# A change to a kernel

A Trainium2 kernel in raw Bass. Each change is traced through the code before it is run; then its result is given, and at the end why.

## The inputs

From the reference program:

~~~python
kernel_name = 'mk_gnn_resnorm_d1_gnn_r64_184bc8'
_drawn_inputs = setup_inputs
def setup_inputs(seed: int=0):
    np.random.seed(seed)
    _w = jnp.asarray
    def _rec_inputs():
        import jax
        import jax.numpy as jnp
        _gk = jax.random.key(seed)
        x = -0.0003713 + 1 * jax.random.normal(jax.random.fold_in(_gk, 1), (50000, 256), jnp.float32)
        src = jax.random.randint(jax.random.fold_in(_gk, 2), (25000,), 0, 50000, jnp.int32)
        dst = jnp.minimum((50000 * jax.random.uniform(jax.random.fold_in(_gk, 3), (25000,)) ** 2.0).astype(jnp.int32), 49999)
        _o = jnp.argsort(dst, stable=True)
        src = src[_o]
        dst = dst[_o]
        return (x, src, dst)
    x, src, dst = _rec_inputs()
    def _L0_gnn_setup():
        import jax, jax.numpy as jnp
        import numpy as np
        N = 50000
        E = 500000
        D = 256
        key = jax.random.key(seed)
        ks = jax.random.split(key, 12)
        s = 0.02
        x = jax.random.normal(ks[0], (N, D), dtype=jnp.float32)
        edge_index = jax.random.randint(ks[1], (2, E), 0, N, dtype=jnp.int64)
        W1 = jax.random.normal(ks[2], (D, 2 * D), dtype=jnp.float32) * s
        b1 = jax.random.normal(ks[3], (D,), dtype=jnp.float32) * s
        W2 = jax.random.normal(ks[4], (D, D), dtype=jnp.float32) * s
        b2 = jax.random.normal(ks[5], (D,), dtype=jnp.float32) * s
        w_ih = jax.random.normal(ks[6], (3 * D, D), dtype=jnp.float32) * s
        w_hh = jax.random.normal(ks[7], (3 * D, D), dtype=jnp.float32) * s
        b_ih = jax.random.normal(ks[8], (3 * D,), dtype=jnp.float32) * s
        b_hh = jax.random.normal(ks[9], (3 * D,), dtype=jnp.float32) * s
        gamma = jnp.ones((D,), dtype=jnp.float32)
        beta = jnp.zeros((D,), dtype=jnp.float32)
        return {'x': x, 'edge_index': edge_index, 'W1': W1, 'b1': b1, 'W2': W2, 'b2': b2, 'w_ih': w_ih, 'w_hh': w_hh, 'b_ih': b_ih, 'b_hh': b_hh, 'gamma': gamma, 'beta': beta}
    _L0_gnn_all = _L0_gnn_setup()
    _L0_gnn_in = {k: v for k, v in _L0_gnn_all.items() if k in ('W1', 'b1', 'W2', 'b2', 'w_ih', 'w_hh', 'b_ih', 'b_hh', 'gamma', 'beta')}
    del _L0_gnn_all
    return {'x': x, 'src': src, 'dst': dst, 'L0_gnn_W1': _L0_gnn_in['W1'], 'L0_gnn_b1': _L0_gnn_in['b1'], 'L0_gnn_W2': _L0_gnn_in['W2'], 'L0_gnn_b2': _L0_gnn_in['b2'], 'L0_gnn_w_ih': _L0_gnn_in['w_ih'], 'L0_gnn_w_hh': _L0_gnn_in['w_hh'], 'L0_gnn_b_ih': _L0_gnn_in['b_ih'], 'L0_gnn_b_hh': _L0_gnn_in['b_hh'], 'L0_gnn_gamma': _L0_gnn_in['gamma'], 'L0_gnn_beta': _L0_gnn_in['beta']}
def setup_inputs(seed=0):
    import zlib
    import numpy as np
    out = dict(_drawn_inputs(seed))
    spreads = {'L0_gnn_gamma': (1.0, 0.2), 'L0_gnn_beta': (0.0, 0.1)}
    factors = {'L0_gnn_W1': 7.12,
     'L0_gnn_b1': 8.0,
     'L0_gnn_W2': 6.92,
     'L0_gnn_b2': 8.0,
     'L0_gnn_w_ih': 6.696,
     'L0_gnn_b_ih': 5.35,
     'L0_gnn_b_hh': 8.0}
    for name, (base, spread) in spreads.items():
        noise = np.random.default_rng([zlib.crc32(name.encode()), seed]).standard_normal(out[name].shape)
        drawn = base * np.exp(spread * noise) if base else spread * noise
        out[name] = jnp.asarray(drawn.astype(out[name].dtype))
    for name, factor in factors.items():
        out[name] = (out[name] * factor).astype(out[name].dtype)
    return out
~~~

## The kernel

This version passes the check below. Parts that the changes do not touch are left out, as marked.

~~~python
from contextlib import ExitStack
import numpy as np
import concourse.bass as bass
from concourse import mybir
P = 128
D = 256
KC = D // P
NODES = 50000
EDGES = 25000
BLOCKS = 392
PAIRS = BLOCKS // 2
NODES_PAD = BLOCKS * P
TILES = 196
EDGES_PAD = TILES * P
EU = 4
QU = 4
TURNS = PAIRS // QU
BROWS = 34
CNT = D
LOC = D + 2
SUMMED = D + 2
HALF = D + 4
ROW = 2 * HALF
# ... lines 24 to 27 left out
EPS_CNT = 1e-8
C_IDENT, C_LOWER, C_UPTO, C_IOTA = 0, P, 2 * P, 3 * P
C_BLOCK = 4 * P
C_CODE = C_BLOCK + BLOCKS
C_PART = C_CODE + TILES
# ... lines 33 to 36 left out
def constants():
# ... lines 38 to 43 left out
    c[:, C_BLOCK:C_BLOCK + BLOCKS] = np.arange(BLOCKS)[None, :]
    t = np.arange(TILES)[None, :]
    c[:, C_CODE:C_CODE + TILES] = (1024 + i[:, None] * T_LOW + t % T_LOW) * 2.0 ** (t // T_LOW - 24)
    c[:, C_PART] = i + 1
# ... lines 48 to 51 left out
def gnn_layer(nc, x, xt, src, dst, w1t, b1, w2, b2, wiht, whht, bih, bhh, gamma, beta, consts, out):
# ... lines 53 to 56 left out
    with ctx:
        def sb(name, shape, dt=f32, until=ctx):
            return until.enter_context(nc.sbuf_tensor(name, shape, dt))
        def sem(name):
            return ctx.enter_context(nc.semaphore(name))
        def sems(name, n):
# ... lines 63 to 68 stand in the diff
        upto = sb("upto", [P, P], fp16)
        iota = sb("iota", [P, P], fp16)
        blocks = sb("blocks", [P, BLOCKS], fp16)
        iota1 = sb("iota1", [P, P])
# ... lines 73 to 77 left out
        slot_row = sb("slot_row", [P, BLOCKS], i32)
        slot_used = sb("slot_used", [P, BLOCKS])
        wxh, wxl = sb("wxh", [P, KC, 3 * D], f32r), sb("wxl", [P, KC, 3 * D], f32r)
        wsh, wsl = sb("wsh", [P, KC, 3 * D], f32r), sb("wsl", [P, KC, 3 * D], f32r)
        bias = sb("bias", [P, 4 * D], f32r)
        ones = sb("ones", [P, P], f32r)
# ... lines 84 to 87 left out
        msg = sb("msg", [P, EU, ROW], f32r)
        ohb = sb("ohb", [P, 2, BLOCKS], fp16)
        rank = sb("rank", [P, 2])
        oha = sb("oha", [P, 2, P], fp16)
        mg = sb("mg", [P, QU, 2, ROW], f32r)
        oh = sb("oh", [P, QU, 2, P], f32r)
        hasrow = sb("hasrow", [P, QU, 2, P], f32r)
        halves = sb("halves", [P, 2])
        top, levf, levi = sb("top", [P, 1]), sb("levf", [1, 1]), sb("levi", [1, 1], i32)
# ... lines 97 to 103 stand in the diff
        w1h, w1l = (sb(n, [P, 2 * KC, D], f32r, until=early) for n in ("w1h", "w1l"))
        stage = sb("stage", [P, 2 * KC, D], until=early)
        bias1, bias1h = (sb(n, [P, D], f32r, until=early) for n in ("bias1", "bias1h"))
        xsrc, xdst = (sb(n, [P, XE, D], until=early) for n in ("xsrc", "xdst"))
        eh, el = (sb(n, [P, 2, 2 * KC * P], f32r, until=early) for n in ("eh", "el"))
        sil = sb("sil", [P, 2, D], until=early)
        w2s, b2s = sb("w2s", [P, KC, D], until=early), sb("b2s", [P, KC, BROWS], until=early)
        brow = sb("brow", [1, 3 * D + 3 * D + D], until=early)
        picked = sb("picked", [P, BLOCKS], fp16, until=early)
        wih, whh = (sb(n, [P, KC, 3 * D], until=early) for n in ("wih", "whh"))
        biash = sb("biash", [BROWS, 4 * D], f32r, until=early)
# ... lines 115 to 124 stand in the diff
        zd, xn = sb("zd", [P, 2, 2 * D]), sb("xn", [P, 2, 2 * D])
        st1, ag1 = sb("st1", [P, QU, 2, 6]), sb("ag1", [P, QU, 2, 2])
        st2, ag2 = sb("st2", [P, QU, 2, 6]), sb("ag2", [P, QU, 2, 2])
        ve1, ve2, rs1, rs2, nmr = (sb(n, [P, QU, 2]) for n in ("ve1", "ve2", "rs1", "rs2", "nmr"))
        tg, uu, yy = sb("tg", [P, 2, 2 * D]), sb("uu", [P, QU, 2 * D]), sb("yy", [P, QU, 2 * D])
        pairs_of_banks = [ctx.enter_context(nc.psum_tensor(f"banks{i}", [P, 2, 512], f32)) for i in range(4)]
# ... lines 131 to 137 stand in the diff
            sem("cst_ready"), sem("w_split"), sem("setup_mm"), sem("setup_cp"), sem("idx_ready"))
        w1_hi, b1_mm, b1_hi, w_hi = sem("w1_hi"), sem("b1_mm"), sem("b1_hi"), sem("w_hi")
        has_zero, node_ready = sem("has_zero"), sem("node_ready")
        got_src, got_dst, e_stored = sems("got_src", XE), sems("got_dst", XE), sems("e_stored", EU)
        e_xt, e_hi, e_lo, e_mm, e_msg, e_loc = (sem(n) for n in ("e_xt", "e_hi", "e_lo", "e_mm", "e_msg", "e_loc"))
        e_mh, e_ml = sem("e_mh"), sem("e_ml")
        e_oh, e_cum, e_rank, e_one, e_tab = (sem(n) for n in ("e_oh", "e_cum", "e_rank", "e_one", "e_tab"))
        idx_now = sem("idx_now")
        pool_passed, dve_passed, sp_passed = sem("pool_passed"), sem("dve_passed"), sem("sp_passed")
        t_step, tab_ready = sem("t_step"), sem("tab_ready")
        lv_top, lv_row, lv_ready = sem("lv_top"), sem("lv_row"), sem("lv_ready")
# ... lines 149 to 156 stand in the diff
            if not isinstance(value, int) or value > 0:
                eng.wait_ge(s, value)
        def need_apart(eng, passed, s, value):
            need(eng, s, value)
            eng.sem_inc(passed)
        def uses(j, slots, u):
            return j // slots if isinstance(j, int) else (j - u) // slots
        def node_turns(eng, parts, first, last):
            def step(q, u):
                for part, lag in parts:
                    if not isinstance(q, int) or 0 <= q + lag < PAIRS:
                        part(q + lag, (u + lag) % QU)
            head = QU * (-(min(lag for _, lag in parts) // QU) + 1)
            tail = PAIRS - QU * -(-max(lag for _, lag in parts) // QU)
            for q in range(first, head):
                step(q, q % QU)
            with eng.Fori(head // QU, tail // QU) as g:
                for u in range(QU):
                    step(g * QU + u, u)
            for q in range(tail, PAIRS + last):
                step(q, q % QU)
# ... lines 178 to 184 left out
        def _(sp):
            loads = [(srci[:, :], src.rearrange("(p t) -> p t", p=P)),
                     (dsti[:, :], dst.rearrange("(p t) -> p t", p=P)), (cst[:, :], consts)]
            for (a, b), done in zip(loads, (ld_e, ld_e, ld_c)):
                sp.dma_start(a, b).then_inc(done, 16)
            sp.dma_start(stage[:, :, :], w1t.rearrange("(k p) n -> p k n", p=P)).then_inc(ld_w1, 16)
            sp.dma_start(brow[:, 6 * D:7 * D], b1.rearrange("(a n) -> a n", a=1)).then_inc(ld_w1, 16)
            more = [(wih[:, :, :], wiht.rearrange("(k p) n -> p k n", p=P)),
# ... lines 193 to 196 left out
                    (gammab[:, :], gamma.rearrange("(a n) -> a n", a=1).to_broadcast([P, D])),
                    (betab[:, 0:D], beta.rearrange("(a n) -> a n", a=1).to_broadcast([P, D])),
                    (betab[:, D:2 * D], beta.rearrange("(a n) -> a n", a=1).to_broadcast([P, D]))]
            for k in range(KC):
                for c in range(2):
                    more.append((b2s[:, k, c:c + 1], b2[k * P:(k + 1) * P].rearrange("(p a) -> p a", a=1)))
            for a, b in more:
                sp.dma_start(a, b).then_inc(ld_w, 16)
            assert len(more) == W_LOADS
            def store_messages(t, u):
                sp.wait_ge(e_ml, t + 1)
                sp.wait_ge(e_loc, t + 1)
                sp.dma_start(messages[bass.ds(t * P, P), :], msg[:, u, :].bitcast(f32)).then_inc(e_stored[u], 16)
            for u in range(EU):
                store_messages(u, u)
            with sp.Fori(1, TILES // EU) as g:
                for u in range(EU):
                    store_messages(g * EU + u, u)
# ... lines 215 to 221 stand in the diff
                with sp.Fori(0, n_levels) as lv:
                    with sp.Fori(0, BLOCKS) as b:
                        n = lv * BLOCKS + b
# ... lines 225 to 230 stand in the diff
            out_pairs = out.rearrange("(r h) d -> r (h d)", h=2)
            def load_x(q, u):
                need(sp, S["n_xl"], q - QU + 1)
                sp.dma_start(xts[:, u, :], xt[bass.ds(q * P, P), :]).then_inc(got_xt[u], 16)
                need(sp, S["n_diff"], q - QU + 1)
                need(sp, S["n_xb"], q - QU + 1)
                sp.dma_start(xs[:, u, :], x_pairs[bass.ds(q * P, P), :]).then_inc(got_x[u], 16)
            def store_y(q, u):
                sp.wait_ge(S["n_y"], q + 1)
                sp.dma_start(out_pairs[bass.ds(q * P, P), :], yy[:, u, :]).then_inc(n_stored[u], 16)
            edges_done(sp)
            sp.wait_ge(tab_ready, 1)
            node_turns(sp, ((load_x, 3), (store_y, -5)), first=-3, last=5)
            for s in range(QU):
                sp.wait_ge(n_stored[s], 16 * TURNS)
        def gather(dst_tile, table, rows, done, bound=None):
            nc.gpsimd.indirect_dma_start(
                out=dst_tile, out_offset=None, in_=rows,
# ... lines 249 to 251 left out
        def _(pool):
            last_row = pool.to_reg(EDGES_PAD - 1)
            nc.gpsimd.memset(msg[:, :, 0:HALF].bitcast(f32), 1.0).then_inc(cst_ready, 1)
            nc.gpsimd.memset(msg[:, :, HALF:ROW].bitcast(f32), 0.0).then_inc(cst_ready, 1)
            pool.wait_ge(ld_e, 32)
            def gather_edges(t0, turn_no, side):
# ... lines 258 to 260 left out
                nc.gpsimd.tensor_copy(src_now[:, side, :], srci[:, bass.ds(t0, EU)]).then_inc(idx_now, 1)
                nc.gpsimd.tensor_copy(dst_now[:, side, :], dsti[:, bass.ds(t0, EU)]).then_inc(idx_now, 1)
# ... lines 263 to 269 left out
            nc.gpsimd.memset(mg[:, :, :, :].bitcast(f32), 0.0).then_inc(node_ready, 1)
            nc.gpsimd.memset(halves[:, :], -0.5).then_inc(node_ready, 1)
            nc.gpsimd.memset(hasrow[:, :, :, :].bitcast(f32), 0.0).then_inc(has_zero, 1)
# ... lines 273 to 276 left out
            nc.gpsimd.memset(hasrow[32:BROWS, :, :, :].bitcast(f32), 1.0).then_inc(node_ready, 1)
# ... lines 278 to 284 left out
            pool.wait_ge(tab_ready, 1)
            def node_stage(summed):
                def copy_rows(q, u):
                    need(pool, S["n_oh"], q - QU + 2)
                    nc.gpsimd.tensor_copy(rows_now[:, 2 * u:2 * u + 4], slot_row[:, bass.ds(2 * q, 4)])\
                        .then_inc(idx_now, 1)
                    pool.wait_ge(idx_now, 2 * E_TURNS + 1 + (q // 2 if isinstance(q, int) else (q - u) // 2 + u // 2))
                def gather_rows(q, u):
                    if u % 2 == 0 and not summed:
                        copy_rows(q, u)
                    for h in range(2):
# ... lines 296 to 302 stand in the diff
                def x_lo(q, u):
                    pool.wait_ge(S["n_xh"], q + 1)
                    need(pool, S["n_mm"], q - QU + 1)
                    nc.gpsimd.tensor_tensor(out=xl[:, u, :], in0=xts[:, u, :], in1=xh[:, u, :].bitcast(f32),
                                            op=ALU.subtract).then_inc(S["n_xl"], 1)
                def add_beta(q, u):
                    need(pool, S["n_u"], q - QU + 1)
                    pool.wait_ge(got_x[u], 16 * (uses(q, QU, u) + 1))
                    nc.gpsimd.tensor_tensor(out=xb[:, u, :], in0=xs[:, u, :], in1=betab[:, :], op=ALU.add)\
                        .then_inc(S["n_xb"], 1)
                def subtract_n(q, u):
                    need(pool, S["n_zd"], q - QU + 1)
                    pool.wait_ge(S["n_tanh"], q + 1)
                    nc.gpsimd.tensor_tensor(out=diff[:, u, :], in0=xs[:, u, :], in1=nt[:, u, :], op=ALU.subtract)\
                        .then_inc(S["n_diff"], 1)
                def inv_std(q, u, var, ve, free, rs, done):
                    pool.wait_ge(var, q + 1)
                    need(pool, free, q - QU + 1)
                    nc.gpsimd.tensor_tensor(out=rs[:, u, :], in0=ve[:, u, :], in1=halves[:, :], op=ALU.pow)\
                        .then_inc(done, 1)
                def inv_std1(q, u):
# ... lines 324 to 330 stand in the diff
            n_levels = pool.value_load(levels[0:1, 0:1], min_val=1, max_val=TILES)
            with pool.If(n_levels > 1):
                with pool.Fori(0, n_levels) as lv:
                    with pool.Fori(0, BLOCKS) as b:
                        n = lv * BLOCKS + b
                        pool.wait_ge(v_rows, lv + 1)
                        pool.wait_ge(v_sum, n + 1)
                        nc.gpsimd.tensor_copy(rows_now[:, 0:1], slot_row[:, bass.ds(b, 1)]).then_inc(v_idx, 1)
                        need_apart(pool, pool_passed, v_idx, n + 1)
                        gather(mg[:, 0, 0, :].bitcast(f32), rows_now[:, 0:1], messages, v_got, last_row)
                pool.wait_ge(v_done, 1)
                pool.wait_ge(tab_ready, 2)
# ... lines 343 to 346 left out
        def _(act):
            def edge_hi(t, u):
                act.wait_ge(e_xt, t + 1)
                need(act, e_mm, t - 1)
                nc.scalar.activation(eh[:, u % 2, :], pe_t[:, u % 2, :], ACT.Copy).then_inc(e_hi, 1)
# ... lines 352 to 355 left out
            def edge_message_hi(t, u):
                act.wait_ge(e_msg, t + 1)
                need(act, e_stored[u], 16 * uses(t, EU, u))
                nc.scalar.activation(msg[:, u, 0:D], sil[:, u % 2, :], ACT.Copy).then_inc(e_mh, 1)
            act.wait_ge(ld_w1, 32)
            nc.scalar.activation(w1h[:, :, :], stage[:, :, :], ACT.Copy).then_inc(w1_hi, 1)
# ... lines 362 to 377 left out
            def gates(q, u):
                act.wait_ge(S["n_mm0"], q + 1)
                need(act, S["n_zd"], q - QU + 1)
                nc.scalar.activation(rz[:, u, 0, :], pn_rz[:, 0, :], ACT.Sigmoid).then_inc(S["n_rz0"], 1)
                act.wait_ge(S["n_mm"], q + 1)
                nc.scalar.activation(rz[:, u, 1, :], pn_rz[:, 1, :], ACT.Sigmoid).then_inc(S["n_rz"], 1)
            def x_hi(q, u):
                act.wait_ge(got_xt[u], 16 * (uses(q, QU, u) + 1))
                need(act, S["n_mm"], q - QU + 1)
                nc.scalar.activation(xh[:, u, :], xts[:, u, :], ACT.Copy).then_inc(S["n_xh"], 1)
# ... lines 388 to 406 stand in the diff
                nc.scalar.activation(nt[:, u, :], npre[:, u % 2, :], ACT.Tanh).then_inc(S["n_tanh"], 1)
            def last_norm(q, u):
                act.wait_ge(S["n_nmr"], q + 1)
                need(act, n_stored[u], 16 * uses(q, QU, u))
                for h in range(2):
                    last = nc.scalar.activation(yy[:, u, h * D:(h + 1) * D], uu[:, u, h * D:(h + 1) * D],
                                                ACT.Identity, bias=nmr[:, u, h:h + 1], scale=rs2[:, u, h:h + 1])
                last.then_inc(S["n_y"], 1)
            act.wait_ge(ld_w, 16 * W_LOADS)
            act.wait_ge(node_ready, 5)
            nc.scalar.activation(wxh[:, :, :], whh[:, :, :], ACT.Copy).then_inc(w_hi, 1)
            for k in range(KC):
                act.wait_ge(setup_mm, k + 1)
                for c, (n0, n1) in enumerate(((0, 2 * D), (2 * D, 3 * D))):
                    nc.scalar.activation(wsh[:, k, n0:n1], p_wc[k][:, c, 0:n1 - n0], ACT.Copy).then_inc(w_hi, 1)
            act.wait_ge(setup_mm, KC + 1)
            for c in range(2):
# ... lines 424 to 430 stand in the diff
            dve.wait_ge(ld_e, 32)
            dve.wait_ge(ld_c, 16)
            steps = [
                lambda: nc.vector.tensor_copy(lower[:, :], cst[:, C_LOWER:C_LOWER + P]),
                lambda: nc.vector.tensor_copy(upto[:, :], cst[:, C_UPTO:C_UPTO + P]),
                lambda: nc.vector.tensor_copy(iota[:, :], cst[:, C_IOTA:C_IOTA + P]),
                lambda: nc.vector.tensor_copy(blocks[:, :], cst[:, C_BLOCK:C_BLOCK + BLOCKS]),
                lambda: nc.vector.tensor_scalar(iota1[:, :], cst[:, C_IOTA:C_IOTA + P], 1.0, None, ALU.add),
# ... lines 439 to 441 left out
                lambda: nc.vector.memset(ones[:, :].bitcast(f32), 1.0),
# ... lines 443 to 451 left out
            nc.vector.scalar_tensor_tensor(out=blkf[:, :], in0=pairf[:, :], scalar=2.0, in1=parityf[:, :],
                                           op0=ALU.mult, op1=ALU.add).then_inc(idx_ready, 1)
            nc.vector.tensor_scalar(locf[:, :], loci[:, :], 1.0, None, ALU.add).then_inc(idx_ready, 1)
# ... lines 455 to 461 left out
            nc.vector.scalar_tensor_tensor(out=bias1[0:2, :], in0=bias1h[0:2, :].bitcast(f32),
                                           scalar=cst[0:2, C_LO1:C_LO1 + 1], in1=pe_m[0:2, 0, 0:D],
                                           op0=ALU.mult, op1=ALU.add).then_inc(w_split, 1)
            dve.wait_ge(cst_ready, 2)
            dve.wait_ge(idx_ready, N_IDX)
            def edge_lo(t, u):
                dve.wait_ge(e_hi, t + 1)
                need(dve, e_mm, t - 1)
                nc.vector.tensor_tensor(el[:, u % 2, :], pe_t[:, u % 2, :], eh[:, u % 2, :].bitcast(f32),
                                        ALU.subtract).then_inc(e_lo, 1)
# ... lines 472 to 475 left out
            def edge_local(t, u):
                need(dve, e_stored[u], 16 * uses(t, EU, u))
                nc.vector.tensor_copy(msg[:, u, LOC:LOC + 1], locf[:, bass.ds(t, 1)]).then_inc(e_loc, 1)
            def edge_message_lo(t, u):
                dve.wait_ge(e_mh, t + 1)
                nc.vector.tensor_tensor(msg[:, u, HALF:HALF + D], sil[:, u % 2, :], msg[:, u, 0:D].bitcast(f32),
                                        ALU.subtract).then_inc(e_ml, 1)
# ... lines 483 to 487 left out
            def edge_slot(t, u):
# ... lines 489 to 491 left out
                nc.vector.tensor_scalar(oha[:, u % 2, :], iota[:, :], r, cst[:, bass.ds(C_CODE + t, 1)],
                                        ALU.is_equal, ALU.mult).then_inc(e_one, 1)
                nc.vector.tensor_copy(ranks[:, bass.ds(t, 1)], r).then_inc(e_one, 1)
# ... lines 495 to 513 left out
            def make_table(step, n, done):
                code = p_tab[:, 0:BLOCKS].bitcast(i32)
                high, low, place_ = (slot_bits[:, k, :] for k in range(3))
                empty, first, row, summed = (slot_parts[:, k, :] for k in range(4))
                nc.vector.tensor_scalar(slot_used[:, :], p_tab[:, 0:BLOCKS], 0.0, None, ALU.is_gt).then_inc(step, 1)
                nc.vector.tensor_scalar(empty, p_tab[:, 0:BLOCKS], 0.0, EMPTY, ALU.is_equal, ALU.mult).then_inc(step, 1)
# ... lines 520 to 527 left out
                nc.vector.scalar_tensor_tensor(out=row, in0=low, scalar=float(P), in1=place_,
                                               op0=ALU.mult, op1=ALU.add).then_inc(step, 1)
                dve.wait_ge(step, n + 7)
                nc.vector.tensor_tensor(summed, first, row, ALU.add).then_inc(step, 1)
                dve.wait_ge(step, n + 8)
                nc.vector.tensor_tensor(slot_row[:, :], summed, empty, ALU.add).then_inc(done, 1)
# ... lines 534 to 541 left out
            nc.vector.tensor_scalar(levi[:, :], levf[:, :], float(P), None, ALU.add).then_inc(lv_top, 1)
# ... lines 543 to 545 left out
            nc.vector.tensor_tensor(wxl[:, :, :], whh[:, :, :], wxh[:, :, :].bitcast(f32), ALU.subtract)\
                .then_inc(setup_cp, 1)
            for k in range(KC):
                for c, (n0, n1) in enumerate(((0, 2 * D), (2 * D, 3 * D))):
                    dve.wait_ge(w_hi, 2 + 2 * k + c)
                    nc.vector.tensor_tensor(wsl[:, k, n0:n1], p_wc[k][:, c, 0:n1 - n0], wsh[:, k, n0:n1].bitcast(f32),
                                            ALU.subtract).then_inc(setup_cp, 1)
            for c in range(2):
                dve.wait_ge(w_hi, 2 + 2 * KC + c)
                nc.vector.scalar_tensor_tensor(
                    out=bias[0:BROWS, c * 2 * D:(c + 1) * 2 * D], in0=biash[:, c * 2 * D:(c + 1) * 2 * D].bitcast(f32),
                    scalar=cst[0:BROWS, C_LO4:C_LO4 + 1], in1=p_bias[0:BROWS, c, :],
                    op0=ALU.mult, op1=ALU.add).then_inc(setup_cp, 1)
            dve.wait_ge(lv_ready, 1)
# ... lines 560 to 567 stand in the diff
                        nc.vector.tensor_scalar(ohb[:, 0, :], blocks[:, :], blkf[:, bass.ds(t, 1)], None,
                                                ALU.is_equal).then_inc(v_oh, 1)
                        nc.vector.tensor_scalar(oha[:, 0, :], iota[:, :], ranks[:, bass.ds(t, 1)],
                                                cst[:, bass.ds(C_CODE + t, 1)], ALU.is_equal, ALU.mult)\
# ... lines 572 to 574 left out
                    nc.vector.tensor_scalar(ranks[:, :], ranks[:, :], float(-P), None, ALU.add).then_inc(v_step, 1)
                    need_apart(dve, dve_passed, v_step, (lv + 1) * (TABLE_STEPS + 1))
                    with dve.Fori(0, BLOCKS) as b:
                        n = lv * BLOCKS + b
                        dve.wait_ge(v_got, n * 16 + 16)
                        nc.vector.tensor_scalar(oh[:, 0, 0, :], iota1[:, :], mg[:, 0, 0, LOC:LOC + 1].bitcast(f32),
                                                slot_used[:, bass.ds(b, 1)], ALU.is_equal, ALU.mult)\
# ... lines 582 to 599 stand in the diff
                for h in range(2):
                    dve.wait_ge(got_m[2 * u + h], 16 * (uses(q, QU, u) + 1))
                    last = nc.vector.tensor_scalar(oh[:, u, h, :], iota1[:, :],
                                                   mg[:, u, h, LOC:LOC + 1].bitcast(f32),
                                                   slot_used[:, bass.ds(q * 2 + h, 1)], ALU.is_equal, ALU.mult)
                last.then_inc(S["n_oh"], 1)
            def gated_h(q, u):
                dve.wait_ge(S["n_rz"], q + 1)
                nc.vector.tensor_tensor(rhn[:, u % 2, :, :], rz[:, u, :, 0:D], pn_n[:, :, 0:D], ALU.mult)\
                    .then_inc(S["n_rhn"], 1)
            def n_input(q, u):
                dve.wait_ge(S["n_rhn"], q + 1)
# ... lines 612 to 629 stand in the diff
                                        diff[:, u, :].rearrange("p (h d) -> p h d", h=2), ALU.mult)\
                    .then_inc(S["n_zd"], 1)
            def x_new(q, u):
                dve.wait_ge(S["n_zd"], q + 1)
                nc.vector.tensor_tensor(xn[:, u % 2, :], zd[:, u % 2, :], nt[:, u, :], ALU.add)\
                    .then_inc(S["n_xn"], 1)
            def stats(q, u, tile, before, st, done):
                dve.wait_ge(before, q + 1)
                for h in range(2):
                    last = nc.vector.bn_stats(st[:, u, h, :], tile[:, h * D:(h + 1) * D])
                last.then_inc(done, 1)
            def aggregate(q, u, before, st, ag, done):
                need_apart(dve, dve_passed, before, q + 1)
                for h in range(2):
                    last = nc.vector.bn_aggr(ag[:, u, h, :], st[:, u, h, :])
                last.then_inc(done, 1)
            def var_eps(q, u, before, ag, ve, done):
                dve.wait_ge(before, q + 1)
                nc.vector.tensor_scalar(ve[:, u, :], ag[:, u, :, 1], EPS_LN, None, ALU.add).then_inc(done, 1)
            def scale_gamma(q, u):
                dve.wait_ge(S["n_a1"], q + 1)
                for h in range(2):
                    last = nc.vector.scalar_tensor_tensor(
                        out=tg[:, u % 2, h * D:(h + 1) * D], in0=xn[:, u % 2, h * D:(h + 1) * D],
                        scalar=ag1[:, u, h, 0:1], in1=gammab[:, :], op0=ALU.subtract, op1=ALU.mult)
                last.then_inc(S["n_tg"], 1)
            def residual(q, u):
# ... lines 657 to 660 left out
                for h in range(2):
                    last = nc.vector.scalar_tensor_tensor(
                        out=uu[:, u, h * D:(h + 1) * D], in0=tg[:, u % 2, h * D:(h + 1) * D],
                        scalar=rs1[:, u, h:h + 1], in1=xb[:, u, h * D:(h + 1) * D], op0=ALU.mult, op1=ALU.add)
                last.then_inc(S["n_u"], 1)
            def minus_mean(q, u):
                dve.wait_ge(S["n_r2"], q + 1)
                nc.vector.scalar_tensor_tensor(out=nmr[:, u, :], in0=ag2[:, u, :, 0], scalar=-1.0, in1=rs2[:, u, :],
                                               op0=ALU.mult, op1=ALU.mult).then_inc(S["n_nmr"], 1)
            def stats1(q, u):
                stats(q, u, xn[:, u % 2, :], S["n_xn"], st1, S["n_s1"])
            def stats2(q, u):
# ... lines 673 to 675 left out
            def aggregate2(q, u):
                aggregate(q, u, S["n_s2"], st2, ag2, S["n_a2"])
            def var_eps1(q, u):
                var_eps(q, u, S["n_a1"], ag1, ve1, S["n_v1"])
# ... lines 680 to 687 stand in the diff
        def _(pe):
            def mm(out_, lhsT, rhs, start, stop, skip=False):
                return nc.tensor.matmul(out_, lhsT, rhs, start=start, stop=stop, skip_group_check=skip)
            pe.wait_ge(ld_c, 16)
            pe.wait_ge(ld_w1, 32)
            mm(pe_m[0:2, 0, 0:D], cst[0:1, C_SEL + 32:C_SEL + 34], brow[:, 6 * D:7 * D], True, True).then_inc(b1_mm, 1)
            def edge_transpose(t, u):
                pe.wait_ge(got_src[u], 16 * (uses(t, EU, u) + 1))
                pe.wait_ge(got_dst[u], 16 * (uses(t, EU, u) + 1))
                need(pe, e_lo, t - 1)
                for c in range(2 * KC):
                    tile = (xsrc if c < KC else xdst)[:, u, (c % KC) * P:(c % KC + 1) * P]
                    last = nc.tensor.transpose(pe_t[:, u % 2, c * P:(c + 1) * P], tile, ident)
                last.then_inc(e_xt, 1)
            def edge_earlier(t, u, first=False):
                pe.wait_ge(e_oh, t + 1)
                mm(p_cum[:, 0:BLOCKS], lower[:, :], ohb[:, u % 2, :], first, True, True).then_inc(e_cum, 1)
            def edge_products(t, u):
# ... lines 706 to 713 left out
                mm(o, ones[:, :], bias1[:, :], False, True).then_inc(e_mm, 1)
            def edge_table(t, u, first=False):
# ... lines 716 to 718 left out
                mm(p_tab[:, 0:BLOCKS], oha[:, u % 2, :], ohb[:, u % 2, :], first, True, True).then_inc(e_tab, 1)
# ... lines 720 to 734 left out
            def segment_products(bank, one_hots, rows):
                mm(bank[:, 0:SUMMED], one_hots, rows[:, 0:SUMMED], True, False)
                return mm(bank[:, 0:SUMMED], one_hots, rows[:, HALF:HALF + SUMMED], False, True)
            pe.wait_ge(lv_top, 1)
            mm(p_cum[0:1, 0:P], top[:, :], ident, True, True).then_inc(lv_row, 1)
# ... lines 740 to 743 left out
            for i in range(KC):
                for c, (n0, n1) in enumerate(((0, 2 * D), (2 * D, 3 * D))):
                    for o in range(KC):
                        last = mm(p_wc[i][:, c, 0:n1 - n0], w2s[:, o, i * P:(i + 1) * P], wih[:, o, n0:n1],
                                  o == 0, o == KC - 1)
                last.then_inc(setup_mm, 1)
# ... lines 750 to 752 left out
            mm(p_bias[0:BROWS, 0, :], sel, brow[:, 0:2 * D], False, False)
            mm(p_bias[0:BROWS, 0, :], sel, brow[:, 3 * D:5 * D], False, True)
            mm(p_bias[0:BROWS, 1, 0:D], sel, brow[:, 5 * D:6 * D], True, True)
            for o in range(KC):
                mm(p_bias[0:BROWS, 1, D:2 * D], b2s[:, o, :], wih[:, o, 2 * D:3 * D], o == 0, False)
            mm(p_bias[0:BROWS, 1, D:2 * D], sel, brow[:, 2 * D:3 * D], False, True).then_inc(setup_mm, 1)
# ... lines 759 to 761 left out
            with pe.If(n_levels > 1):
                pe.sem_inc(v_tab)
                pe.sem_inc(v_sum)
                with pe.Fori(0, n_levels) as lv:
                    def level_tile(t, first):
                        pe.wait_ge(v_oh, (lv * TILES + t) * 2 + 2)
                        mm(p_tab[:, 0:BLOCKS], oha[:, 0, :], ohb[:, 0, :], first, True, True).then_inc(v_tab, 1)
                    level_tile(0, True)
                    with pe.Fori(1, TILES) as t:
# ... lines 771 to 793 stand in the diff
                pe.wait_ge(S["n_has"], q + 1)
                def part(o, side, h, n0, n1, first, last=False):
                    hi, lo, whi, wlo = side
                    for c in range(KC):
                        a, b = (t[:, (2 * h + c) * P:(2 * h + c + 1) * P] for t in (hi, lo))
                        mm(o, a, whi[:, c, n0:n1], first and c == 0, False)
                        mm(o, a, wlo[:, c, n0:n1], False, False)
                        mm(o, b, whi[:, c, n0:n1], False, last and c == KC - 1)
                x_ = xh[:, u, :], xl[:, u, :], wxh, wxl
                s_ = sh[:, u % 2, :], sl[:, u % 2, :], wsh, wsl
                for h in range(2):
                    has = hasrow[:, u, h, :]
                    o_rz, o_h, o_i = pn_rz[:, h, :], pn_n[:, h, 0:D], pn_n[:, h, D:2 * D]
                    need(pe, S["n_rz0" if h == 0 else "n_rz"], q)
                    part(o_rz, x_, h, 0, 2 * D, True)
                    part(o_rz, s_, h, 0, 2 * D, False)
                    mm(o_rz, has, bias[:, 0:2 * D], False, True)
                    if h == 0:
                        need(pe, S["n_npre"], q)
                    part(o_h, x_, h, 2 * D, 3 * D, True)
# ... lines 814 to 820 stand in the diff
    from concourse.bass_utils import run_bass_kernel_spmd
    def arr(a):
        return np.ascontiguousarray(np.asarray(a))
    x, src, dst = arr(x), arr(src), arr(dst)
    xp = np.zeros((NODES_PAD, D), x.dtype)
    xp[:NODES] = x
    pad = EDGES_PAD - EDGES
    srcp = np.concatenate([src, (NODES_PAD - 1 - 2 * np.arange(pad)).astype(src.dtype)])
    xt = xp.reshape(PAIRS, P, 2, KC, P).transpose(0, 4, 2, 3, 1).reshape(PAIRS * P, 2 * D)
# ... lines 830 to 845 left out
~~~

## The check

Each version is built for the chip and then run in the instruction-level simulator with its race detector on. The run must end, and the outputs must be finite and agree with the reference within bounds. A version can fail by a data race, a semaphore race, a deadlock, NaN or inf, wrong values, a read of memory that it has not written, or a refusal by the build. The simulator fills memory that was never written with NaN and refuses most reads of bytes that still belong to an earlier tile. The race detector takes semaphore waits and drains, with what follows from them, as order. Queue order serves between TensorE's matmuls and transposes, except in the row-tile case below; on another engine it does not order a compute instruction's write after an earlier compute instruction's read, whatever the distance. It also counts as data races, when nothing orders them, two engines on one PSUM bank and 32-partition quadrant, reads included; two matmuls from different row tiles of one tiling mode into one bank and quadrant; and two Pool instructions in which different Q7 cores both read or both write the same 16 partitions, the cores being counted from each operand's start partition. A wait on an engine's compute instruction covers its earlier compute instructions. Most reads of SBUF or PSUM bytes last written under another tensor's name are refused, padding included.

## Change 1, to the kernel above

~~~diff
--- before.py
+++ after.py
@@ -63,6 +63,7 @@
             return [sem(f"{name}{i}") for i in range(n)]
         messages = nc.dram_tensor("messages", [EDGES_PAD, ROW], f32, kind="Internal").ap()
         sums = nc.dram_tensor("sums", [NODES_PAD, ROW], f32, kind="Internal").ap()
+        means = nc.dram_tensor("means", [NODES_PAD, ROW], f32, kind="Internal").ap()
         cst = sb("cst", [P, C_ALL])
         ident = cst[:, C_IDENT:C_IDENT + P]
         lower = sb("lower", [P, P], fp16)
@@ -97,7 +98,10 @@
         levels = sb("levels", [1, 1], i32)
         early = ExitStack()
         before, total = sb("before", [P, ROW], f32r, until=early), sb("total", [P, 2, SUMMED], until=early)
-        put = sb("put", [P, ROW], f32r, until=early)
+        put, put_mean = sb("put", [P, ROW], f32r, until=early), sb("put_mean", [P, ROW], f32r, until=early)
+        count_eps_now, count_inv_now = sb("count_eps_now", [P, 1], until=early), sb("count_inv_now", [P, 1], until=early)
+        mean_now = sb("mean_now", [P, D], until=early)
+        node_used = sb("node_used", [P, BLOCKS], until=early)
         slot_bits, slot_parts = sb("slot_bits", [P, 3, BLOCKS], i32, until=early), sb("slot_parts", [P, 4, BLOCKS], until=early)
         parity, place, pairi, loci = (sb(n, [P, TILES], i32, until=early) for n in ("parity", "place", "pairi", "loci"))
         pairf, parityf = sb("pairf", [P, TILES], until=early), sb("parityf", [P, TILES], until=early)
@@ -115,10 +119,10 @@
         early.close()
         xs, xts = sb("xs", [P, QU, 2 * D]), sb("xts", [P, QU, 2 * D])
         xh, xl = sb("xh", [P, QU, 2 * D], f32r), sb("xl", [P, QU, 2 * D], f32r)
-        mean = sb("mean", [P, 2, 2, D])
+        mean = sb("mean", [P, 2, 2 * D])
         sh, sl = sb("sh", [P, 2, 2 * D], f32r), sb("sl", [P, 2, 2 * D], f32r)
         xb = sb("xb", [P, QU, 2 * D])
-        cnt_eps, rcount = sb("cnt_eps", [P, QU, 2]), sb("rcount", [P, QU, 2])
+        cnt_eps, rcount = sb("cnt_eps", [P, 2, 2, P]), sb("rcount", [P, 2, 2, P])
         rz = sb("rz", [P, QU, 2, 2 * D])
         rhn, npre = sb("rhn", [P, 2, 2, D]), sb("npre", [P, 2, 2 * D])
         nt, diff = sb("nt", [P, QU, 2 * D]), sb("diff", [P, QU, 2 * D])
@@ -131,7 +135,8 @@
         pe_t, pe_m = pairs_of_banks[0], pairs_of_banks[1]
         p_cum, p_tab = pairs_of_banks[2][:, 0, :], pairs_of_banks[2][:, 1, :]
         p_wc, p_bias = pairs_of_banks[0:2], pairs_of_banks[3]
-        pn_t, pn_s, pn_rz, pn_n = pairs_of_banks
+        pn_s, pn_rz, pn_n = pairs_of_banks[0:2], pairs_of_banks[2], pairs_of_banks[3]
+        p_sum = pairs_of_banks[1][:, 0, :]
         ld_w1, ld_w = sem("ld_w1"), sem("ld_w")
         ld_e, ld_c = sem("ld_e"), sem("ld_c")
         cst_ready, w_split, setup_mm, setup_cp, idx_ready = (
@@ -149,8 +154,9 @@
         v_zero, v_oh, v_tab, v_step, v_rows = (sem(n) for n in ("v_zero", "v_oh", "v_tab", "v_step", "v_rows"))
         v_idx, v_got, v_one, v_sum, v_prev = (sem(n) for n in ("v_idx", "v_got", "v_one", "v_sum", "v_prev"))
         v_acc, v_add, v_put, v_done = (sem(n) for n in ("v_acc", "v_add", "v_put", "v_done"))
+        v_mean_hi, v_mean, v_put_mean = sem("v_mean_hi"), sem("v_mean"), sem("v_put_mean")
         got_x, got_xt, got_m, n_stored = sems("got_x", QU), sems("got_xt", QU), sems("got_m", 2 * QU), sems("n_stored", QU)
-        names = ("n_oh n_xh n_xl n_seg n_ce n_rc n_mean n_st n_sh n_has n_sl n_mm0 n_mm n_rz0 n_rz n_rhn n_npre n_tanh"
+        names = ("n_oh n_xh n_xl n_seg n_ce n_rc n_mean n_sh n_has n_sl n_mm0 n_mm n_rz0 n_rz n_rhn n_npre n_tanh"
                  " n_diff n_xb n_zd n_xn n_s1 n_a1 n_v1 n_r1 n_tg n_u n_s2 n_a2 n_v2 n_r2 n_nmr n_y").split()
         S = {n: sem(n) for n in names}
         def need(eng, s, value):
@@ -215,7 +221,7 @@
             sp.wait_ge(lv_ready, 1)
             n_levels = sp.value_load(levels[0:1, 0:1], min_val=1, max_val=TILES)
             with sp.If(n_levels > 1):
-                sp.wait_ge(v_zero, 2)
+                sp.wait_ge(v_zero, 3)
                 with sp.Fori(0, BLOCKS) as b:
                     sp.dma_start(sums[bass.ds(b * P, P), :], put[:, :].bitcast(f32)).then_inc(v_put, 16)
                     need_apart(sp, sp_passed, v_put, b * 16 + 16)
@@ -225,6 +231,9 @@
                         sp.dma_start(before[:, :].bitcast(f32), sums[bass.ds(b * P, P), :]).then_inc(v_prev, 16)
                         need_apart(sp, sp_passed, v_add, n + 1)
                         sp.dma_start(sums[bass.ds(b * P, P), :], put[:, :].bitcast(f32)).then_inc(v_put, 16)
+                        need_apart(sp, sp_passed, v_mean, n + 1)
+                        sp.dma_start(means[bass.ds(b * P, P), :], put_mean[:, :].bitcast(f32)).then_inc(v_put_mean, 16)
+                        need_apart(sp, sp_passed, v_put_mean, n * 16 + 16)
                         need_apart(sp, sp_passed, v_put, n * 16 + 16 * (BLOCKS + 1))
                 sp.sem_inc(v_done)
             x_pairs = x.rearrange("(r h) d -> r (h d)", h=2)
@@ -296,7 +305,7 @@
                         to = mg[:, u, h, :].bitcast(f32)
                         need_apart(pool, pool_passed, S["n_seg"], q - QU + 1)
                         if summed:
-                            nc.gpsimd.dma_start(to, sums[bass.ds((q * 2 + h) * P, P), :])\
+                            nc.gpsimd.dma_start(to, means[bass.ds((q * 2 + h) * P, P), :])\
                                 .then_inc(got_m[2 * u + h], 16)
                         else:
                             gather(to, rows_now[:, 2 * u + h:2 * u + h + 1], messages, got_m[2 * u + h], last_row)
@@ -324,7 +333,11 @@
                     inv_std(q, u, S["n_v1"], ve1, S["n_u"], rs1, S["n_r1"])
                 def inv_std2(q, u):
                     inv_std(q, u, S["n_v2"], ve2, S["n_y"], rs2, S["n_r2"])
-                node_turns(pool, ((gather_rows, 4), (inv_std1, -3), (inv_std2, -4), (x_lo, 2), (add_beta, -1),
+                def s_lo(q, u):
+                    pool.wait_ge(S["n_sh"], q + 1)
+                    nc.gpsimd.tensor_tensor(out=sl[:, u % 2, :], in0=mean[:, u % 2, :], in1=sh[:, u % 2, :].bitcast(f32),
+                                            op=ALU.subtract).then_inc(S["n_sl"], 1)
+                node_turns(pool, ((gather_rows, 4), (inv_std1, -3), (inv_std2, -4), (s_lo, 1), (x_lo, 2), (add_beta, -1),
                                   (subtract_n, -1)), first=-4, last=4)
             pool.wait_ge(ld_w, 16 * (W_LOADS))
             pool.wait_ge(lv_ready, 1)
@@ -388,19 +401,12 @@
             def has_edges(q, u):
                 act.wait_ge(S["n_seg"], q + 1)
                 need(act, S["n_mm"], q - QU + 1)
-                nc.scalar.activation(hasrow[0:2, u, :, :], pn_s[0:2, :, 384:384 + P], ACT.Sign)\
+                nc.scalar.activation(hasrow[0:2, u, :, :], pn_s[u % 2][0:2, :, D:D + P], ACT.Sign)\
                     .then_inc(S["n_has"], 1)
-            def mean_rows(q, u):
-                act.wait_ge(S["n_rc"], q + 1)
-                need(act, S["n_st"], q - 1)
-                for h in range(2):
-                    last = nc.scalar.activation(mean[:, u % 2, h, :], pn_s[:, h, 0:D], ACT.Copy,
-                                                scale=rcount[:, u, h:h + 1])
-                last.then_inc(S["n_mean"], 1)
             def s_hi(q, u):
-                act.wait_ge(S["n_st"], q + 1)
+                act.wait_ge(S["n_mean"], q + 1)
                 need(act, S["n_mm"], q - 1)
-                nc.scalar.activation(sh[:, u % 2, :], pn_t[:, u % 2, :], ACT.Copy).then_inc(S["n_sh"], 1)
+                nc.scalar.activation(sh[:, u % 2, :], mean[:, u % 2, :], ACT.Copy).then_inc(S["n_sh"], 1)
             def tanh(q, u):
                 act.wait_ge(S["n_npre"], q + 1)
                 need(act, S["n_xn"], q - QU + 1)
@@ -424,7 +430,7 @@
                 nc.scalar.activation(biash[:, c * 2 * D:(c + 1) * 2 * D], p_bias[0:BROWS, c, :], ACT.Copy)\
                     .then_inc(w_hi, 1)
             edges_done(act)
-            node_turns(act, ((gates, -1), (s_hi, 1), (x_hi, 2), (tanh, -1), (has_edges, 2), (mean_rows, 2),
+            node_turns(act, ((gates, -1), (s_hi, 1), (x_hi, 2), (tanh, -1), (has_edges, 2),
                              (last_norm, -4)), first=-2, last=5)
         @block.vector
         def _(dve):
@@ -560,8 +566,9 @@
             n_levels = dve.value_load(levels[0:1, 0:1], min_val=1, max_val=TILES)
             with dve.If(n_levels > 1):
                 nc.vector.memset(put[:, :].bitcast(f32), 0.0).then_inc(v_zero, 1)
-                dve.wait_ge(v_zero, 1)
-                nc.vector.tensor_copy(put[:, LOC:LOC + 1], cst[:, C_PART:C_PART + 1]).then_inc(v_zero, 1)
+                nc.vector.memset(put_mean[:, :].bitcast(f32), 0.0).then_inc(v_zero, 1)
+                dve.wait_ge(v_zero, 2)
+                nc.vector.tensor_copy(put_mean[:, LOC:LOC + 1], cst[:, C_PART:C_PART + 1]).then_inc(v_zero, 1)
                 with dve.Fori(0, n_levels) as lv:
                     with dve.Fori(0, TILES) as t:
                         dve.wait_ge(v_tab, lv * TILES + t + 1)
@@ -582,18 +589,31 @@
                             .then_inc(v_one, 1)
                         dve.wait_ge(v_sum, n + 2)
                         dve.wait_ge(v_prev, n * 16 + 16)
-                        nc.vector.tensor_tensor(total[:, 0, :], pn_s[:, 0, 0:SUMMED],
+                        nc.vector.tensor_tensor(total[:, 0, :], p_sum[:, 0:SUMMED],
                                                 before[:, 0:SUMMED].bitcast(f32), ALU.add).then_inc(v_acc, 1)
-                        dve.wait_ge(v_acc, n * 3 + 1)
+                        dve.wait_ge(v_acc, n * 6 + 1)
                         nc.vector.tensor_tensor(total[:, 1, :], total[:, 0, :],
                                                 before[:, HALF:HALF + SUMMED].bitcast(f32), ALU.add)\
                             .then_inc(v_acc, 1)
-                        dve.wait_ge(v_acc, n * 3 + 2)
+                        dve.wait_ge(v_acc, n * 6 + 2)
                         nc.vector.tensor_copy(put[:, 0:SUMMED], total[:, 1, :]).then_inc(v_acc, 1)
-                        dve.wait_ge(v_acc, n * 3 + 3)
+                        nc.vector.tensor_scalar(count_eps_now[:, :], total[:, 1, CNT:CNT + 1], EPS_CNT, None, ALU.add)\
+                            .then_inc(v_acc, 1)
+                        nc.vector.tensor_scalar(node_used[:, bass.ds(b, 1)], total[:, 1, CNT:CNT + 1], 1.0, None,
+                                                ALU.min)
+                        dve.wait_ge(v_acc, n * 6 + 4)
                         nc.vector.tensor_tensor(put[:, HALF:HALF + SUMMED], total[:, 1, :],
                                                 put[:, 0:SUMMED].bitcast(f32), ALU.subtract).then_inc(v_add, 1)
-                nc.vector.memset(slot_used[:, :], 1.0).then_inc(tab_ready, 1)
+                        nc.vector.reciprocal(count_inv_now[:, :], count_eps_now[:, :]).then_inc(v_acc, 1)
+                        dve.wait_ge(v_acc, n * 6 + 5)
+                        nc.vector.tensor_scalar(mean_now[:, :], total[:, 1, 0:D], count_inv_now[:, :], None, ALU.mult)\
+                            .then_inc(v_acc, 1)
+                        dve.wait_ge(v_acc, n * 6 + 6)
+                        nc.vector.tensor_copy(put_mean[:, 0:D], mean_now[:, :]).then_inc(v_mean_hi, 1)
+                        need_apart(dve, dve_passed, v_mean_hi, n + 1)
+                        nc.vector.tensor_tensor(put_mean[:, HALF:HALF + D], mean_now[:, :],
+                                                put_mean[:, 0:D].bitcast(f32), ALU.subtract).then_inc(v_mean, 1)
+                nc.vector.tensor_copy(slot_used[:, :], node_used[:, :]).then_inc(tab_ready, 1)
                 dve.wait_ge(tab_ready, 2)
             def one_hot(q, u):
                 need(dve, S["n_seg"], q - QU + 1)
@@ -612,18 +632,22 @@
                 need(dve, S["n_tanh"], q - 1)
                 nc.vector.tensor_tensor(npre[:, u % 2, :].rearrange("p (h d) -> p h d", h=2), rhn[:, u % 2, :, :],
                                         pn_n[:, :, D:2 * D], ALU.add).then_inc(S["n_npre"], 1)
-            def s_lo(q, u):
-                dve.wait_ge(S["n_sh"], q + 1)
-                nc.vector.tensor_tensor(sl[:, u % 2, :], pn_t[:, u % 2, :], sh[:, u % 2, :].bitcast(f32),
-                                        ALU.subtract).then_inc(S["n_sl"], 1)
             def count_eps(q, u):
-                dve.wait_ge(S["n_has"], q + 1)
-                nc.vector.tensor_scalar(cnt_eps[:, u, :], pn_s[:, :, CNT], EPS_CNT, None, ALU.add)\
+                dve.wait_ge(S["n_seg"], q + 1)
+                nc.vector.tensor_scalar(cnt_eps[:, u % 2, :, :], pn_s[u % 2][:, :, D:D + P], EPS_CNT, None, ALU.add)\
                     .then_inc(S["n_ce"], 1)
             def count_inv(q, u):
                 dve.wait_ge(S["n_ce"], q + 1)
-                need(dve, S["n_mean"], q - QU + 1)
-                nc.vector.reciprocal(rcount[:, u, :], cnt_eps[:, u, :]).then_inc(S["n_rc"], 1)
+                nc.vector.reciprocal(rcount[:, u % 2, :, :], cnt_eps[:, u % 2, :, :]).then_inc(S["n_rc"], 1)
+            def mean_columns(q, u):
+                dve.wait_ge(S["n_rc"], q + 1)
+                need(dve, S["n_sl"], q - 1)
+                for h in range(2):
+                    last = nc.vector.tensor_tensor(
+                        mean[:, u % 2, h * D:(h + 1) * D].rearrange("p (c n) -> p c n", c=KC),
+                        pn_s[u % 2][:, h, 0:D].rearrange("p (c n) -> p c n", c=KC),
+                        rcount[:, u % 2, h:h + 1, :].to_broadcast([P, KC, P]), ALU.mult)
+                last.then_inc(S["n_mean"], 1)
             def z_diff(q, u):
                 dve.wait_ge(S["n_diff"], q + 1)
                 nc.vector.tensor_tensor(zd[:, u % 2, :].rearrange("p (h d) -> p h d", h=2), rz[:, u, :, D:2 * D],
@@ -680,8 +704,8 @@
             def var_eps2(q, u):
                 var_eps(q, u, S["n_a2"], ag2, ve2, S["n_v2"])
             edges_done(dve)
-            node_turns(dve, ((gated_h, -1), (s_lo, 1), (n_input, -1), (z_diff, -2), (count_eps, 2), (residual, -3),
-                             (count_inv, 2), (x_new, -2), (minus_mean, -4), (stats2, -3), (stats1, -2),
+            node_turns(dve, ((gated_h, -1), (z_diff, -2), (n_input, -1), (count_eps, 2), (residual, -3),
+                             (count_inv, 2), (x_new, -2), (mean_columns, 2), (minus_mean, -4), (stats2, -3), (stats1, -2),
                              (aggregate2, -3), (one_hot, 3), (aggregate1, -2), (var_eps2, -3), (var_eps1, -2),
                              (scale_gamma, -2)), first=-3, last=4)
         @block.tensor
@@ -771,23 +795,19 @@
                         level_tile(t, False)
                     with pe.Fori(0, BLOCKS) as b:
                         pe.wait_ge(v_one, lv * BLOCKS + b + 1)
-                        segment_products(pn_s[:, 0, :], oh[:, 0, 0, :], mg[:, 0, 0, :]).then_inc(v_sum, 1)
+                        segment_products(p_sum, oh[:, 0, 0, :], mg[:, 0, 0, :]).then_inc(v_sum, 1)
             def segment_sum(q, u):
                 pe.wait_ge(S["n_oh"], q + 1)
-                need(pe, S["n_mean"], q)
+                need(pe, S["n_mean"], q - 1)
+                need(pe, S["n_has"], q - 1)
                 for h in range(2):
-                    one_hots, rows = oh[:, u, h, :], mg[:, u, h, :]
-                    segment_products(pn_s[:, h, :], one_hots, rows)
-                    last = mm(pn_s[:, h, 384:384 + P], rows[:, CNT:CNT + P], one_hots, True, True)
+                    one_hots, rows, bank = oh[:, u, h, :], mg[:, u, h, :], pn_s[u % 2][:, h, :]
+                    for c in range(KC):
+                        sum_ = bank[:, c * P:(c + 1) * P]
+                        mm(sum_, rows[:, c * P:(c + 1) * P], one_hots, True, False)
+                        mm(sum_, rows[:, HALF + c * P:HALF + (c + 1) * P], one_hots, False, True)
+                    last = mm(bank[:, D:D + P], ones[:, :], one_hots, True, True)
                 last.then_inc(S["n_seg"], 1)
-            def s_transpose(q, u):
-                pe.wait_ge(S["n_mean"], q + 1)
-                need(pe, S["n_sl"], q - 1)
-                for h in range(2):
-                    for c in range(KC):
-                        last = nc.tensor.transpose(pn_t[:, u % 2, (2 * h + c) * P:(2 * h + c + 1) * P],
-                                                   mean[:, u % 2, h, c * P:(c + 1) * P], ident)
-                last.then_inc(S["n_st"], 1)
             def products(q, u):
                 pe.wait_ge(S["n_xl"], q + 1)
                 pe.wait_ge(S["n_sl"], q + 1)
@@ -814,7 +834,7 @@
                     mm(o_h, has, bias[:, 2 * D:3 * D], False, True)
                     part(o_i, s_, h, 2 * D, 3 * D, True)
                     mm(o_i, has, bias[:, 3 * D:4 * D], False, True).then_inc(S["n_mm0" if h == 0 else "n_mm"], 1)
-            node_turns(pe, ((s_transpose, 1), (segment_sum, 2), (products, 0)), first=-2, last=0)
+            node_turns(pe, ((segment_sum, 2), (products, 0)), first=-2, last=0)
 def kernel(x, src, dst, L0_gnn_W1, L0_gnn_b1, L0_gnn_W2, L0_gnn_b2, L0_gnn_w_ih, L0_gnn_w_hh,
            L0_gnn_b_ih, L0_gnn_b_hh, L0_gnn_gamma, L0_gnn_beta):
     import concourse.bacc as bacc
~~~

### Trace

1. The hunks, in order.
   - A new DRAM tensor `means`.
   - New early SBUF: `put_mean`, `count_eps_now`, `count_inv_now`, `mean_now`, `node_used`.
   - `mean` becomes [P, 2, 2D]; `cnt_eps` and `rcount` become [P, 2, 2, P].
   - PSUM names: `pn_s` is now the list of pairs 0 and 1, `pn_t` is gone, `p_sum` is pair 1 bank 0, and `pn_rz`, `pn_n` stay on pairs 2 and 3.
   - Semaphores: `v_mean_hi`, `v_mean`, `v_put_mean` are new and `n_st` is removed.
   - SP: `v_zero` reaches 3, and a store of `put_mean` is added.
   - Pool: summed rows come from `means`, and `s_lo` moves here.
   - ACT: `has_edges` reads columns D:D+P of `pn_s[u % 2]`, `mean_rows` goes, and `s_hi` reads `mean`.
   - DVE: the level loop has six `v_acc` steps, `slot_used` is copied from `node_used`, `count_eps` waits on `n_seg` instead of `n_has`, and `mean_columns` is new.
   - PE: `segment_sum` produces transposed sums and counts, and `s_transpose` goes.

2. Initial level values. Is `v_zero` at 3 reachable? The two memsets and the `tensor_copy` into `put_mean` each give 1, so the total is 3. Column CNT of `put_mean` stays 0 and LOC is i+1. SUMMED is D+2, so LOC of `put` now stays 0; the later stage reads LOC only from `means` on the summed path. This closes.

3. `v_acc` arithmetic. In block n the increments are total 0 (6n+1), total 1 (6n+2), `put` (6n+3), `count_eps_now` (6n+4), reciprocal (6n+5) and `mean_now` (6n+6). For n=0 the waits are 1, 2, 4, 5, 6. For n=391 they are 2347, 2348, 2350, 2351, 2352, and n=392 starts at 2353. `node_used` has no increment, but `need_apart(dve, dve_passed, v_mean_hi, n + 1)` waits on a later DVE instruction and so covers it before the final copy. The counts agree.

4. Reuse of `put`, `put_mean` and `mean_now`. SP stores `put` after `v_add`, stores `put_mean` after `v_mean`, then waits `v_put_mean` at 16n+16 and `v_put` at 16n+16·393. Only after that does it load the next `before`, and DVE waits `v_prev` before rewriting anything. `v_mean` also covers the last read of `mean_now`. Pool's reads of `means` come after `v_done`, which SP raises after the last store has landed. Each block row of `means` has been written by then. This closes.

5. Values. On the summed path row p of a block has LOC p+1 and `slot_used` = min(count, 1), so `oh` is diagonal with 1 on used nodes. `ones` transposed times `oh` gives count 1 or 0, and the mean is multiplied by 1/(1+1e-8), which is 1 in fp32. An unused node gives 0 times 1e8, which is 0 and finite. On the direct path the count is the number of edges in the one-hot column. Both means come out right, already with features on partitions, which is the layout `part` slices as (2h+c)·P.

6. PSUM groups in `segment_sum`. In one bank, c=0 runs start then stop, c=1 starts over, then the count group starts. The Trainium skill's PSUM page says `first_mm` clears bits and not data, and each earlier group has ended, so all 384 columns stay good. One bank holds 512 fp32, so the output fits.

7. Bank reuse. `segment_sum(q)` waits `n_mean` and `n_has` at q-1, which means turns up to q-2 have been read by DVE and ACT. Turn 2 writes pair 0 after turn 0's readers finish. PE against each reader is ordered.

8. Does the move of `s_lo` to Pool make a cycle? In step g Pool reaches `s_lo(g+1)` after `gather_rows(g+4)` (wants `n_seg` g+1 and `n_oh` g+2, both produced at lower steps), `inv_std1(g-3)` and `inv_std2(g-4)` (variances from DVE step g-1). `mean_columns(g+2)` wants `n_sl` g+1, from Pool's step g-1. `s_hi(g+1)` wants `n_mean` g+2, from DVE's step g-1. No cycle. Both operands of Pool's subtraction are SBUF, so it is legal. `sl` is rewritten only after `n_sh`, which follows `n_mm` at q-1.

9. DVE reuse of the two-slot buffers. `count_inv(q)` overwrites `rcount` of turn q-2. `mean_columns(q-1)` waited `n_rc` at q, whose instruction is later than `mean_columns(q-2)`, so that read is covered. `cnt_eps` is covered by the same wait. `mean` waits `n_sl` at q-1, and `s_lo` itself followed `n_sh`, so both its readers are done.

10. ACT against DVE on the segment banks. `has_edges(q)` has `act.wait_ge(S["n_seg"], q + 1)` and `need(act, S["n_mm"], q - QU + 1)`, then reads `pn_s[u % 2][0:2, :, D:D + P]`. `count_eps(q)` has only `dve.wait_ge(S["n_seg"], q + 1)` and reads `pn_s[u % 2][:, :, D:D + P]`. At q=0 both touch the two banks of pair 0, quadrant 0, and both are released by the same `n_seg` = 1. The removed line `dve.wait_ge(S["n_has"], q + 1)` had put DVE second. Does anything else order them?

11. Testing DVE after ACT. In step g DVE has run `gated_h(g-1)` (`n_rz`), `z_diff(g-2)` (`n_diff`) and `n_input(g-1)` before `count_eps(g+2)`. `n_rz` at g is signalled in ACT's step g before `has_edges(g+2)` is issued, and `n_diff` rests on an earlier tanh. At g=-2 none of these parts exist. `count_inv` and `mean_columns` add only `n_ce`, `n_rc` and `n_sl` at q-1, so no wait reaches `n_has` at q+1.

12. Testing ACT after DVE. In step g ACT has passed `s_hi(g+1)` with `n_mean` g+2, covering DVE's turn g+1, and `tanh(g-1)` with `n_npre` g, an instruction ahead of `count_eps(g+2)` on DVE. Nothing waits for `n_ce` or `n_mean` of turn g+2. `mean_columns(g+2)` likewise reads the same banks unordered against `has_edges(g+2)`. For g=10, turn 12 in pair 0 is open in the same way; at the last turn, 195, it is pair 1. The skill's PSUM page states that ScalarE and VectorE reads of one bank and quadrant collide even when both only read.

13. Weighing. The level loop, the counts, the reused buffers and the values close. The new PSUM reads do not: `has_edges` and `count_eps` are freed together by `n_seg`, with no wait between them, from the first node turn onward, and probably coincide in time as well. No earlier failure was found in the printed lines. The forecast is a data race on the PSUM banks of `pn_s`.

Verdict before the run: it fails with a data race (chance of passing: 4 in 100).

### Result

The version failed with a data race.

~~~text
PsumBankConflict: PSUM bank conflict (core 0): Activation READ(banks0) and the earlier DVE READ(banks0) both use PSUM bank 0, partitions 0-31, and nothing orders them: the earlier instruction is DVE instruction #1413 and engine Activation is only synchronized with DVE instructions through #1412.
Prior Instruction I-2513 : DVE TensorScalarPtr wait:S[n_seg]>=1 out=[dt.float32@cnt_eps_set:[[512, 128], [1, 256]]] in=[dt.float32@banks0_set+256:[[1024, 128], [512, 2], [1, 128]], 0.00000001] op0=AluOpType.add reverse0=False op1=AluOpType.bypass reverse1=False apply_transpose=False is_tensor_scalar_addr=False is_scalar_tensor_tensor=False is_tensor_tensor_scan=False negate_second_output=False  update:S[n_ce]++1
Current Instruction I-1688 : ACT Activation wait:S[n_seg]>=1 out=[dt.float32r@hasrow_set:[[1024, 2], [1, 256]]] in=[dt.float32@banks0_set+256:[[1024, 2], [512, 2], [1, 128]], 0, 1, 0] func=ActivationFunctionType.Sign  update:S[n_has]++1
~~~

## Trying a fix

Step 10: I-2513, DVE #1413, is `count_eps`; I-1688 is `has_edges`; both wait only `n_seg` >= 1 before reading bank 0. `count_eps` needs `n_has` again, which also covers `mean_columns`. Separately, SP must await the `node_used` copy before `load_x` reuses early bytes.

~~~diff
--- before.py
+++ after.py
@@ -237,4 +237,5 @@
                         need_apart(sp, sp_passed, v_put, n * 16 + 16 * (BLOCKS + 1))
                 sp.sem_inc(v_done)
+                sp.wait_ge(tab_ready, 2)
             x_pairs = x.rearrange("(r h) d -> r (h d)", h=2)
             out_pairs = out.rearrange("(r h) d -> r (h d)", h=2)
@@ -634,5 +635,5 @@
                                         pn_n[:, :, D:2 * D], ALU.add).then_inc(S["n_npre"], 1)
             def count_eps(q, u):
-                dve.wait_ge(S["n_seg"], q + 1)
+                dve.wait_ge(S["n_has"], q + 1)
                 nc.vector.tensor_scalar(cnt_eps[:, u % 2, :, :], pn_s[u % 2][:, :, D:D + P], EPS_CNT, None, ALU.add)\
                     .then_inc(S["n_ce"], 1)
~~~

ACT now reads first, and both DVE readers follow. `has_edges(g+2)` depends only on DVE work ahead of `count_eps(g+2)`, so no cycle appears. `node_used` likely overlaps `xts`; SP's `tab_ready` 2 orders its last read before `load_x`, and DVE reaches that increment without `v_done`. A hidden fault in left-out lines or in the wider rearrangement remains the main risk. Chance of passing: 83 in 100.

The patched version passed the check.

The pass confirms the bank order in the simulator; the patched version was not run on a chip. The `n_has` wait cures the fault and keeps the rest of the change. The SP wait plays no part in the reported fault. "SP must await the `node_used` copy" is unproven: the printed declarations make an overlap with `xts` likely, but the addresses are not shown, and no run tested that hunk alone. If the bytes do overlap, the wait is needed, since nothing else printed orders the copy's read before `load_x`. It stands inside `with sp.If(n_levels > 1):`, and the message suggests that the failing run skipped that branch: two levels of 392 blocks, with eleven DVE instructions in each block, would put `count_eps` far beyond DVE instruction #1413. The pass therefore probably says nothing about this wait.

## Why change 1 failed

The deciding rule, stated in the check and in the Trainium skill's PSUM page, is that two engines may not use one bank and 32-partition quadrant unordered, reads included. Before the change, `count_eps` waited for `has_edges`, and `mean_rows` waited for `n_rc`, which follows `count_eps`. That page measured ScalarE reads against VectorE reads raising `PSUM_COLLISION` on trn2, with mostly wrong data; a chip would be harmed whenever the two reads overlap.

The trace in hindsight. The forecast before the first run was right. Steps 10 to 12 decided it, and they hold: step 10 named the pair and the removed wait, and steps 11 and 12 tested both directions for another order. The second pair, `mean_columns` against `has_edges`, is in step 12 but not in the message; the patched version closes it through `n_has`, `n_ce` and `n_rc`. Its pass also supports steps 6 to 9 and the direct path of step 5 in the simulator. Steps 2 to 4 and the summed path of step 5 concern the branch for `n_levels > 1`, which the runs probably skipped, so they rest on the reading alone. Step 13 went too far in saying that the reused buffers close: `node_used` is an early tensor, no wait of SP in the level loop covers its last read, and no step asked whether `load_x` can write its bytes before that read. That the reads would probably coincide in time was a guess, and no run shows it.

To carry over. When a change replaces a wait on another engine's reader by a wait on the common producer, list every reader of that PSUM bank and quadrant on each engine and check that some wait still orders them, even where both only read.
